# PSUM placement and reuse of the edge-count windows: six slots across the two psE banks, and the matching PE wait

A Trainium2 kernel in raw Bass, reviewed for correctness before it was run.

## The reference

~~~python
import numpy as np
import jax
import jax.numpy as jnp
def _softmax(x, axis=-1):
    return jax.nn.softmax(x, axis=axis)
def _gelu(x):
    return jax.nn.gelu(x, approximate=True)
def _silu(x):
    return jax.nn.silu(x)
def _sigmoid(x):
    return jax.nn.sigmoid(x)
def _layernorm(x, axis=-1, eps=1e-05):
    m = jnp.mean(x, axis=axis, keepdims=True)
    v = jnp.var(x, axis=axis, keepdims=True)
    return (x - m) / jnp.sqrt(v + eps)
def _scatter_add(tgt, idx, src, axis=0):
    return tgt.at[idx].add(src)
def _segment_sum(src, seg, n):
    return jax.ops.segment_sum(src, seg, n)
kernel_name = 'mk_gnn_resnorm_d2_gnn_r16_3ba587'
def setup_inputs(seed: int=0):
    np.random.seed(seed)
    _w = jnp.asarray
    def _rec_inputs():
        import jax
        import jax.numpy as jnp
        _gk = jax.random.key(seed)
        x = -0.0002117 + 1 * jax.random.normal(jax.random.fold_in(_gk, 1), (625, 512), jnp.float32)
        _s = jax.random.randint(jax.random.fold_in(_gk, 2), (10000,), 0, 625, jnp.int32)
        _d = jax.random.randint(jax.random.fold_in(_gk, 3), (10000,), 0, 625, jnp.int32)
        _loop = jnp.arange(625, dtype=jnp.int32)
        src = jnp.concatenate([_s, _d, _loop])
        dst = jnp.concatenate([_d, _s, _loop])
        _o = jnp.argsort(dst, stable=True)
        src = src[_o]
        dst = dst[_o]
        edge_type_2 = jax.random.randint(jax.random.fold_in(_gk, 12), (20625,), 0, 2, jnp.int32)
        return (x, src, dst, edge_type_2)
    x, src, dst, edge_type_2 = _rec_inputs()
    def _L0_gnn_setup():
        import jax, jax.numpy as jnp
        import numpy as np
        N = 3125
        E = 50000
        D = 512
        def _gcn_conv(x, edge_index, W, b):
            n = x.shape[0]
            xw = x @ W.T
            loop = jnp.arange(n, dtype=edge_index.dtype)
            row = jnp.concatenate([edge_index[0], loop])
            col = jnp.concatenate([edge_index[1], loop])
            deg = jax.ops.segment_sum(jnp.ones_like(row, dtype=xw.dtype), col, num_segments=n)
            dinv = jnp.where(deg > 0, jax.lax.rsqrt(deg), 0.0)
            norm = dinv[row] * dinv[col]
            msgs = norm[:, None] * xw[row]
            out = jax.ops.segment_sum(msgs, col, num_segments=n)
            return out + b
        def _batch_norm(h, gamma, beta, eps=1e-05):
            mean = jnp.mean(h, axis=0)
            var = jnp.var(h, axis=0)
            return (h - mean) * jax.lax.rsqrt(var + eps) * gamma + beta
        key = jax.random.key(seed)
        k1, k2, k3, k4, k5, k6 = jax.random.split(key, 6)
        x = jax.random.normal(k1, (N, D), dtype=jnp.float32)
        edge_index = jax.random.randint(k2, (2, E), 0, N, dtype=jnp.int64)
        W = jax.random.normal(k3, (D, D), dtype=jnp.float32) * (1.0 / np.sqrt(D))
        b = jnp.zeros((D,), dtype=jnp.float32)
        gamma = jnp.ones((D,), dtype=jnp.float32)
        beta = jnp.zeros((D,), dtype=jnp.float32)
        return {'x': x, 'edge_index': edge_index, 'W': W, 'b': b, 'gamma': gamma, 'beta': beta}
    _L0_gnn_all = _L0_gnn_setup()
    _L0_gnn_in = {k: v for k, v in _L0_gnn_all.items() if k in ('W', 'b', 'gamma', 'beta')}
    del _L0_gnn_all
    def _L1_gnn_setup():
        import jax, jax.numpy as jnp
        import numpy as np
        NUM_RELATIONS = 2
        NUM_BASES = 30
        HIDDEN = 512
        N_NODES = 625
        N_EDGES = 10000
        def rgcn_gate_layer(x, row, col, edge_type, basis, att, gate_w, root, bias):
            H = x.shape[1]
            w = jnp.einsum('rb,bio->rio', att, basis)
            x_j = x[col]
            msgs = []
            for r in range(NUM_RELATIONS):
                gate = jax.nn.sigmoid(x_j @ gate_w[r, :, 0])
                msgs.append(gate[:, None] * x_j @ w[r])
            msg = jnp.where((edge_type == 0)[:, None], msgs[0], msgs[1])
            agg = jax.ops.segment_sum(msg, row, num_segments=x.shape[0])
            return agg + x @ root + bias
        key = jax.random.key(seed)
        ks = jax.random.split(key, 16)
        H, R, B = (HIDDEN, NUM_RELATIONS, NUM_BASES)
        bound = 1.0 / np.sqrt(B * H)
        u = lambda k, shape: jax.random.uniform(k, shape, jnp.float32, -bound, bound)
        inp = {'x': jax.random.normal(ks[0], (N_NODES, H), jnp.float32), 'edge_index': jax.random.randint(ks[1], (2, N_EDGES), 0, N_NODES, jnp.int32), 'edge_type': jax.random.randint(ks[2], (N_EDGES,), 0, R, jnp.int32), 'basis1': u(ks[3], (B, H, H)), 'att1': u(ks[4], (R, B)), 'gate_w1': u(ks[5], (R, H, 1)), 'root1': u(ks[6], (H, H)), 'bias1': u(ks[7], (H,)), 'basis2': u(ks[8], (B, H, H)), 'att2': u(ks[9], (R, B)), 'gate_w2': u(ks[10], (R, H, 1)), 'root2': u(ks[11], (H, H)), 'bias2': u(ks[12], (H,))}
        return inp
    _L1_gnn_all = _L1_gnn_setup()
    _L1_gnn_in = {k: v for k, v in _L1_gnn_all.items() if k in ('basis1', 'att1', 'gate_w1', 'root1', 'bias1', 'basis2', 'att2', 'gate_w2', 'root2', 'bias2')}
    del _L1_gnn_all
    return {'x': x, 'src': src, 'dst': dst, 'edge_type_2': edge_type_2, 'L0_gnn_W': _L0_gnn_in['W'], 'L0_gnn_b': _L0_gnn_in['b'], 'L0_gnn_gamma': _L0_gnn_in['gamma'], 'L0_gnn_beta': _L0_gnn_in['beta'], 'L1_gnn_basis1': _L1_gnn_in['basis1'], 'L1_gnn_att1': _L1_gnn_in['att1'], 'L1_gnn_gate_w1': _L1_gnn_in['gate_w1'], 'L1_gnn_root1': _L1_gnn_in['root1'], 'L1_gnn_bias1': _L1_gnn_in['bias1'], 'L1_gnn_basis2': _L1_gnn_in['basis2'], 'L1_gnn_att2': _L1_gnn_in['att2'], 'L1_gnn_gate_w2': _L1_gnn_in['gate_w2'], 'L1_gnn_root2': _L1_gnn_in['root2'], 'L1_gnn_bias2': _L1_gnn_in['bias2']}
def reference(x, src, dst, edge_type_2, L0_gnn_W, L0_gnn_b, L0_gnn_gamma, L0_gnn_beta, L1_gnn_basis1, L1_gnn_att1, L1_gnn_gate_w1, L1_gnn_root1, L1_gnn_bias1, L1_gnn_basis2, L1_gnn_att2, L1_gnn_gate_w2, L1_gnn_root2, L1_gnn_bias2):
    import jax
    import jax.numpy as jnp
    def _L0_gnn_ref(x, edge_index, W, b, gamma, beta):
        import jax, jax.numpy as jnp
        import numpy as np
        N = 3125
        E = 50000
        D = 512
        def _gcn_conv(x, edge_index, W, b):
            n = x.shape[0]
            xw = x @ W.T
            loop = jnp.arange(n, dtype=edge_index.dtype)
            row = jnp.concatenate([edge_index[0], loop])
            col = jnp.concatenate([edge_index[1], loop])
            deg = jax.ops.segment_sum(jnp.ones_like(row, dtype=xw.dtype), col, num_segments=n)
            dinv = jnp.where(deg > 0, jax.lax.rsqrt(deg), 0.0)
            norm = dinv[row] * dinv[col]
            msgs = norm[:, None] * xw[row]
            out = jax.ops.segment_sum(msgs, col, num_segments=n)
            return out + b
        def _batch_norm(h, gamma, beta, eps=1e-05):
            mean = jnp.mean(h, axis=0)
            var = jnp.var(h, axis=0)
            return (h - mean) * jax.lax.rsqrt(var + eps) * gamma + beta
        identity = x
        h = _gcn_conv(x, edge_index, W, b)
        h = _batch_norm(h, gamma, beta)
        h = jax.nn.gelu(h, approximate=False)
        return h + identity
    def _L1_gnn_ref(x, edge_index, edge_type, basis1, att1, gate_w1, root1, bias1, basis2, att2, gate_w2, root2, bias2):
        import jax, jax.numpy as jnp
        import numpy as np
        NUM_RELATIONS = 2
        NUM_BASES = 30
        HIDDEN = 512
        N_NODES = 625
        N_EDGES = 10000
        def rgcn_gate_layer(x, row, col, edge_type, basis, att, gate_w, root, bias):
            H = x.shape[1]
            w = jnp.einsum('rb,bio->rio', att, basis)
            x_j = x[col]
            msgs = []
            for r in range(NUM_RELATIONS):
                gate = jax.nn.sigmoid(x_j @ gate_w[r, :, 0])
                msgs.append(gate[:, None] * x_j @ w[r])
            msg = jnp.where((edge_type == 0)[:, None], msgs[0], msgs[1])
            agg = jax.ops.segment_sum(msg, row, num_segments=x.shape[0])
            return agg + x @ root + bias
        row, col = (edge_index[0], edge_index[1])
        h = jax.nn.relu(rgcn_gate_layer(x, row, col, edge_type, basis1, att1, gate_w1, root1, bias1))
        out = rgcn_gate_layer(h, row, col, edge_type, basis2, att2, gate_w2, root2, bias2)
        return out
    edge_index = jnp.stack([src, dst])
    x = _layernorm(x + _L0_gnn_ref(x, edge_index, L0_gnn_W, L0_gnn_b, L0_gnn_gamma, L0_gnn_beta), axis=-1)
    x = _layernorm(x + _L1_gnn_ref(x, edge_index, edge_type_2, L1_gnn_basis1, L1_gnn_att1, L1_gnn_gate_w1, L1_gnn_root1, L1_gnn_bias1, L1_gnn_basis2, L1_gnn_att2, L1_gnn_gate_w2, L1_gnn_root2, L1_gnn_bias2), axis=-1)
    return x
_drawn_inputs = setup_inputs
def setup_inputs(seed=0):
    import zlib
    import numpy as np
    out = dict(_drawn_inputs(seed))
    spreads = {'L0_gnn_b': (0.0, 0.8), 'L0_gnn_gamma': (1.0, 0.2), 'L0_gnn_beta': (0.0, 0.1)}
    factors = {'L1_gnn_basis1': 8.0,
     'L1_gnn_att1': 8.0,
     'L1_gnn_gate_w1': 8.0,
     'L1_gnn_root1': 8.0,
     'L1_gnn_bias1': 8.0,
     'L1_gnn_basis2': 8.0,
     'L1_gnn_att2': 8.0,
     'L1_gnn_gate_w2': 8.0,
     'L1_gnn_root2': 7.223,
     'L1_gnn_bias2': 8.0}
    for name, (base, spread) in spreads.items():
        noise = np.random.default_rng([zlib.crc32(name.encode()), seed]).standard_normal(out[name].shape)
        drawn = base * np.exp(spread * noise) if base else spread * noise
        out[name] = jnp.asarray(drawn.astype(out[name].dtype))
    for name, factor in factors.items():
        out[name] = (out[name] * factor).astype(out[name].dtype)
    return out
~~~

## The kernel before

This version passed the check below.

Parts that the change does not touch are left out, as marked.

~~~python
import itertools
from contextlib import ExitStack
import numpy as np
import concourse.bass as bass
from concourse import mybir
F32 = mybir.dt.float32
F32R = mybir.dt.float32r
F16 = mybir.dt.float16
BF16 = mybir.dt.bfloat16
U16 = mybir.dt.uint16
I32 = mybir.dt.int32
ALU = mybir.AluOpType
ACT = mybir.ActivationFunctionType
AX = mybir.AxisListType
P = 128
N = 625
D = 512
E = 20625
NB = 30
R = 2
PC = 125
NC = N // PC
KC = D // P
N2 = N + 1
HALF = ((0, 320), (320, N2 - 320))
T = -(-E // P)
G = 6
NG = T // G
SG = 3
NW = T // SG
W = 16
WIN = R * W
BW = N - 1 + W
ROWS = T // 2
V_GATE, V_BIAS1, V_B, V_GAMMA, V_BETA, NV = 0, 2 * R, 2 * R + 1, 2 * R + 2, 2 * R + 3, 2 * R + 4
assert T == NG * G and T == 2 * ROWS and G == 2 * SG
KB = 16
MB = D // KB
CH = 8
SUB = 4
JB = MB // CH
BG = P // KB
RING = 4
OH = 3 * G
KEYS = NC * WIN
PLACES = PC + PC % 2
WBLK = 6
EPS = 1e-5
WIDE = PC // 16 * 16
SWAPPED = [i ^ 1 for i in range(32)]
FAR = 1024.0
ROUNDING = 1.5 * 2.0 ** 23
def gnn_block(nc, x, src, dst, etype, W0, b0, gamma, beta,
              basis1, att1, gate1, root1, bias1, basis2, att2, gate2, root2, bias2, out):
    ctx = ExitStack()
    def sem(name):
        return ctx.enter_context(nc.semaphore(name))
    def sb(name, shape, dt, scope=ctx):
        return scope.enter_context(nc.sbuf_tensor(name, shape, dt))
# ... lines 60 to 74 left out
    with ctx:
# ... lines 76 to 116 left out
        ident16 = sb("ident16", [P, P], BF16)
        iota_f = sb("iota_f", [P, KEYS], F16)
        ones_r = sb("ones_r", [PC, P], F32R)
        ones_f = sb("ones_f", [P, P], F32)
# ... lines 121 to 128 left out
        S = sb("S", [P, 2, 2, SUB, KB, R], F32)
# ... lines 130 to 143 left out
        psM = ctx.enter_context(nc.psum_tensor("psM", [P, 4, 512], F32))
        psE = ctx.enter_context(nc.psum_tensor("psE", [P, 2, 512], F32))
        psW = ctx.enter_context(nc.psum_tensor("psW", [P, 2, 512], F32))
# ... lines 147 to 170 left out
        key_ready, adj_used = sem("key_ready"), sem("adj_used")
        win_added = sem("win_added")
        in_turned = sem("in_turned")
        xw_ready = sem("xw_ready")
# ... lines 175 to 192 left out
        AHEAD_OF_ATT = 2
# ... lines 194 to 211 left out
        NBB = -(-NC * R * NC // 4)
        BB_STEPS = [[]] + [[b for b in (2 * i, 2 * i + 1) if b < NBB] for i in range(2 * KC - 1)]
# ... lines 214 to 224 left out
        EARLY = -(-HALF[0][1] // PC)
# ... lines 226 to 246 left out
        def bank(name):
            return psM[:, uses[name] % 4, :]
        def wait_full(eng, name):
            eng.wait_ge(main_full, uses[name] + 1)
        def release(ins, name, by):
            assert releaser[uses[name]] == by
            ins.then_inc(free_act if by == "act" else free_dve, 1)
        def wait_free(pe, name):
            before = uses[name] - 4
            if before >= 0:
                by = releaser[before]
                pe.wait_ge(free_act if by == "act" else free_dve, releaser[:before + 1].count(by))
        def natural(ap):
            return ap.rearrange("p (k m) -> p m k", k=2 * KB)
        def in_q(ap):
            return ap.rearrange("p (m k) -> p m k", k=2 * KB)
        def q_as_natural(ap):
            return ap.rearrange("p (m k) -> p k m", k=2 * KB)
        def as_natural(ap):
            return ap.rearrange("p (k m) -> p k m", k=2 * KB)
        def bases(q):
            first = min(BG * q, NB - BG)
            return slice(first, first + BG)
        def own(q):
            return BG * q - bases(q).start
        SUMMED = (1, 2, 3)
        AT_ORDER = (1, 0, 2, 3, 4)
        def at_sums(c):
            at = SUMMED.index(c) * BW
            return oh_key[0:PC].rearrange("p t k -> p (t k)").bitcast(U16)[:, at:at + N2]
        def wait_at(eng, c):
            if c in SUMMED:
                eng.wait_ge(at_from_sum, SUMMED.index(c) + 1)
            else:
                eng.wait_ge(at_ready, [a for a in range(NC) if a not in SUMMED].index(c) + 1)
        FIRST_IN = 21
        def turned_from(i):
            what, c = turned[i]
            n = slice(c * PC, (c + 1) * PC)
            if what == "xT":
                return xT[:, :, n], bank(turned[i])[:, 0:KC * PC].rearrange("p (k n) -> p k n", k=KC)
            return w0T[:, c, :], bank(turned[i])
        def w_block(L, kc):
            b = L * KC + kc
            return w03[:, b % WBLK] if b % WBLK < 4 else w45[:, b % WBLK - 4]
        TURN_AT = {2: (NC, NC + 1), 3: (NC + 2, NC + 3)}
        MERGE_AT = {17: 0}
        MORE_AT = 14
        LOW_AT = {19: 0}
        def edge_rows(eng, a, v, arrived):
            whole = E // (2 * P)
            eng.dma_start(rows_i[0:whole, a], v[0:whole * 2 * P].rearrange("(t h e) -> t h e", h=2, e=P)) \
                .then_inc(arrived, 16)
            eng.dma_start(rows_i[whole:ROWS, a].rearrange("t h e -> t (h e)")[:, 0:E - whole * 2 * P],
                          v[whole * 2 * P:E].rearrange("(t e) -> t e", t=1)).then_inc(arrived, 16)
        block = ctx.enter_context(nc.Block())
        @block.sync
        def _(sp):
            sp.wait_ge(rows_set, 3)
            edge_rows(sp, 1, dst, dst_in)
            for p in (slice(0, WIDE), slice(WIDE, PC)):
                sp.dma_start(xs[p], x.rearrange("(c p) o -> p c o", p=PC)[p]).then_inc(x_in, 16)
            for j in range(JB):
                sp.dma_start(w0_raw[32 * j:32 * j + 32], W0.rearrange("(k c j) o -> j k c o", k=2 * KB, c=KC)[j]) \
                    .then_inc(w0_in, 16)
            def load(n):
                L, c, q = n // (CH * SUB), n // SUB % CH, n % SUB
                if n >= RING:
                    sp.wait_ge(basis_used, n - RING + 1)
                rows = (basis1, basis2)[L][bases(q)].rearrange("b (k h c j) o -> c h (b k) (j o)", k=KB, h=2, c=KC)
                sp.dma_start(ring[:, n % RING].rearrange("p j o -> p (j o)"), rows[c // 2, c % 2]) \
                    .then_inc(basis_in[n % RING], 16)
            for n in range(2 * CH * SUB):
                load(n)
                if n == RING - 1:
                    for row, vec in ((V_GATE, gate1[:, :, 0]), (V_GATE + R, gate2[:, :, 0]), (V_BIAS1, bias1.unsqueeze(0)),
                                     (V_B, b0.unsqueeze(0)), (V_GAMMA, gamma.unsqueeze(0)), (V_BETA, beta.unsqueeze(0))):
                        sp.dma_start(vec_rows[row:row + vec.shape[0], :], vec).then_inc(vec_in, 16)
            for c in range(NC):
                sp.wait_ge(o_ready, c + 1)
                for p in (slice(0, WIDE), slice(WIDE, PC)):
                    sp.dma_start(out.rearrange("(c p) o -> p c o", p=PC)[p, c], xs[p, c]).then_inc(out_done, 16)
            sp.wait_ge(out_done, 16 * 2 * NC)
        @block.gpsimd
        def _(pool):
            chained = [0]
            def link(ins):
                chained[0] += 1
                ins.then_inc(pchain, 1)
                pool.wait_ge(pchain, chained[0])
            at = E % P
            for a, value in enumerate((-1, N - 1, 0)):
                nc.gpsimd.memset(rows_i[64:ROWS, a, 1, at:], value).then_inc(rows_set, 1)
            pool.wait_ge(rows_set, 3)
            link(nc.gpsimd.memset(ident[:], 0.0))
            nc.gpsimd.affine_select(out=ident[:], in_=ident[:], compare_op=ALU.not_equal, fill=1.0, base=0,
                                    pattern=[[-1, P]], channel_multiplier=1).then_inc(consts, 1)
            nc.gpsimd.iota(iota_f[:], pattern=[[1, KEYS]], base=0, channel_multiplier=0,
                           allow_small_or_imprecise_dtypes=True).then_inc(consts, 1)
            nc.gpsimd.memset(mhalf[:], -0.5).then_inc(consts, 1)
# ... lines 347 to 352 left out
            link(nc.gpsimd.tensor_tensor(gmm[0:1, 2, :], gmm[0:1, 1, :], gmm[0:1, 0, :], ALU.subtract))
            link(nc.gpsimd.tensor_scalar(gmm[0:1, 2, :], gmm[0:1, 2, :], -(W - 1) / 2.0, 1.0 / W, ALU.add, ALU.mult))
            link(nc.gpsimd.tensor_scalar(gmm[0:1, 2, :], gmm[0:1, 2, :], ROUNDING, ROUNDING, ALU.add, ALU.subtract))
            n = NW
            while n > 1:
                link(nc.gpsimd.tensor_tensor(gmm[0:1, 2, 0:n // 2], gmm[0:1, 2, 0:n // 2], gmm[0:1, 2, n - n // 2:n], ALU.add))
                n -= n // 2
            link(nc.gpsimd.tensor_scalar(more_f[:], gmm[0:1, 2, 0:1], float(N // W), None, ALU.min))
# ... lines 361 to 403 left out
            for c in range(NC):
                pool.wait_ge(var_ready, KC + NC + 1 + c)
                inverse_root(lrs[:, c:c + 1], 1)
        @block.tensor
        def _(pe):
            last = [None]
            def mm3(o, l_hi, l_lo, r_hi, r_lo, start, stop):
                nc.tensor.matmul(o, l_hi, r_hi, start=start, stop=False)
                nc.tensor.matmul(o, l_hi, r_lo, start=False, stop=False)
                last[0] = nc.tensor.matmul(o, l_lo, r_hi, start=False, stop=stop)
            def done():
                last[0].then_inc(main_full, 1)
            def basis_part(n):
# ... lines 417 to 425 left out
                for j in range(JB):
                    m = nc.tensor.matmul(psW[32 * j:32 * j + 32, cc % 2, :],
                                         S[:, cc % 2, cc // CH, q].rearrange("p k r -> p (k r)"),
                                         ring[:, n % RING, j, :], start=(q == 0), stop=(q == SUB - 1))
# ... lines 430 to 437 left out
            def edges_turned(name, a):
                wait_free(pe, name)
                for h in range(2):
                    last[0] = nc.tensor.transpose(bank(name)[:, h:T:2], rows_f[:, a, h, :],
                                                  ident[0:ROWS, 0:ROWS])
                done()
# ... lines 444 to 446 left out
            for i, h in itertools.product(range(2), range(2)):
                last[0] = nc.tensor.transpose(bank("minmax")[0:1, i * T + h:(i + 1) * T:2], mm[:, i, h:h + 1],
                                              ident[0:ROWS, 0:ROWS])
            done()
# ... lines 451 to 453 left out
            edges_turned("etype", 2)
            def turn(i):
                what, c = turned[i]
                pe.wait_ge(x_in if what == "xT" else w0_in, 32 if what == "xT" else 16 * JB)
                wait_free(pe, (what, c))
                for k in range(KC):
                    if what == "xT":
                        last[0] = nc.tensor.transpose(bank(("xT", c))[:, k * PC:(k + 1) * PC],
                                                      xs[:, c, k * P:(k + 1) * P], ident[0:PC, 0:PC])
                    else:
                        last[0] = nc.tensor.transpose(bank(("w0T", c))[:, k * P:(k + 1) * P],
                                                      w0_raw[:, k, c * P:(c + 1) * P], ident[:])
                done()
            def xw_part(i):
                c, k = i // KC, i % KC
                n = slice(c * PC, (c + 1) * PC)
                pe.wait_ge(in_turned, NC + 1 + k if c == 0 else NC + KC)
                if k == 0:
                    wait_free(pe, ("xw", c))
                last[0] = nc.tensor.matmul(bank(("xw", c))[0:PC, :], xT[:, k, n], w0T[:, k], start=(k == 0), stop=(k == KC - 1))
                if k == KC - 1:
                    done()
            pe.wait_ge(base_ready, 1)
            wait_free(pe, "base")
            last[0] = nc.tensor.matmul(bank("base")[:, 0:NW], ones_f[0:1, :], gmm[0:1, 0, :], start=True, stop=True)
            done()
            for i in range(AHEAD_OF_ATT):
                turn(i)
            pe.wait_ge(att_in, 16 * 2)
            pe.wait_ge(spread_ready, SUB + 1)
            wait_free(pe, "att")
            for q in range(SUB):
                last[0] = nc.tensor.matmul(bank("att")[:, 2 * R * q:2 * R * (q + 1)],
                                           spread[:, q * P:(q + 1) * P],
                                           att_t[:].rearrange("p l r -> p (l r)"), start=True, stop=True)
            done()
            steps_done = [0]
            def xw_upto(n):
                for i in range(steps_done[0], n):
                    xw_part(i)
                steps_done[0] = max(steps_done[0], n)
            for i in range(AHEAD_OF_ATT, NC):
                turn(i)
            for g in range(NG):
                pe.wait_ge(key_ready, g + 1)
                if g >= 2:
                    pe.wait_ge(win_added, 2 * (g - 1))
                for j in range(G):
                    t = g * G + j
                    at = j // SG * KEYS
                    nc.tensor.matmul(psE[0:PC, g % 2, at:at + KEYS], oh_src[:, g % 3, j * P:j * P + PC],
                                     oh_key[:, t % OH, :], start=(j % SG == 0), stop=(j % SG == SG - 1)) \
                        .then_inc(adj_used, 1)
                for i in TURN_AT.get(g, ()):
                    turn(i)
                xw_upto(3 * (g - 1) // 4)
                basis_upto(7 * g // 10 - 2)
            pe.wait_ge(rounds_ready, 1)
            more = nc.values_load(more_i[0:1, 0:1], engines=[mybir.EngineType.PE], min_val=0, max_val=N // W)
            with pe.If(more > 0):
                with pe.Fori(0, more) as r:
                    with pe.Fori(0, T) as t:
                        pe.wait_ge(gen_ready, r * T + t + 1)
                        nc.tensor.matmul(psE[0:PC, 0, 0:KEYS], oh_src[:, 0, 0:PC], oh_key[:, 0, :],
                                         start=True, stop=True).then_inc(gen_used, 1)
            xw_upto(NC * KC)
            wait_free(pe, "deg")
            for s in AT_ORDER:
                wait_at(pe, s)
                for c in range(NC):
                    last[0] = nc.tensor.matmul(bank("deg")[0:PC, 2 * c:2 * c + 2], AT[:, s, c * PC:(c + 1) * PC],
                                               ones_r[:, 0:2], start=(s == AT_ORDER[0] and c == 0),
                                               stop=(s == AT_ORDER[-1] and c == NC - 1), skip_group_check=True)
                if s == AT_ORDER[1]:
                    basis_upto(17)
            done()
            pe.wait_ge(vec_permuted, 1)
            wait_free(pe, "vec")
            for k in range(KC):
                last[0] = nc.tensor.transpose(bank("vec")[:, k * NV:(k + 1) * NV], vec_rows_q[:, k * P:(k + 1) * P],
                                              ident[0:NV, 0:NV])
            done()
            basis_upto(19)
            def aggregate0(f, halves):
                for h in halves:
                    wait_free(pe, ("agg0", f, h))
                for s in range(NC):
                    pe.wait_ge(z_ready, s + 1)
                    for h in halves:
                        a, n = HALF[h]
                        for i in range(2):
                            last[0] = nc.tensor.matmul(bank(("agg0", f, h))[:, 0:n], z[:, i, s, f * P:(f + 1) * P],
                                                       AT[:, s, a:a + n], start=(s == 0 and i == 0),
                                                       stop=(s == NC - 1 and i == 1))
                        if s == NC - 1:
                            done()
            def counts_turned(step):
                for b in BB_STEPS[step]:
                    wait_free(pe, ("bb", b))
                    o = bank(("bb", b)).bitcast(BF16)
                    for i, q in enumerate(range(4 * b, min(4 * b + 4, NC * R * NC))):
                        d, t, s = q // (R * NC), q // NC % R, q % NC
                        last[0] = nc.tensor.transpose(o[0:PC, i * P:i * P + PC],
                                                      B[:, s, t, d * PC:(d + 1) * PC].bitcast(BF16),
                                                      ident16[0:PC, 0:PC])
# ... lines 559 to 561 left out
            for i, (c0, c1) in enumerate(((0, 4), (4, NC))):
                wait_free(pe, ("dinv", i))
                for c in range(c0, c1):
                    last[0] = nc.tensor.matmul(bank(("dinv", i))[:, (c - c0) * PC:(c - c0 + 1) * PC],
                                               ones_f[0:PC, :], diag[:, c, :], start=True, stop=True)
                done()
# ... lines 568 to 576 left out
            for c in range(NC):
                pe.wait_ge(gelu_done, KC)
                wait_free(pe, ("g", c))
                for f in range(KC):
                    last[0] = nc.tensor.transpose(bank(("g", c))[0:PC, f * P:(f + 1) * P],
                                                  hf[:, f, c * PC:(c + 1) * PC], ident[:])
                done()
            basis_upto(33)
            def x1_turned(c):
                pe.wait_ge(x1_ready, c + 1)
                wait_free(pe, ("x1T", c))
                for k in range(KC):
                    last[0] = nc.tensor.transpose(bank(("x1T", c))[:, k * PC:(k + 1) * PC],
                                                  xs[:, c, k * P:(k + 1) * P], ident[0:PC, 0:PC])
                done()
# ... lines 592 to 606 left out
            def gates_and_z(L):
                if L == 0:
                    pe.wait_ge(gw_ready, 1)
                for h, (a, n) in enumerate(HALF):
# ... lines 611 to 613 left out
                    for k in range(KC):
                        for i in range(2):
                            last[0] = nc.tensor.matmul(bank(("gate_rows", L, h))[0:2 * R, 0:n],
                                                       gw_hl[:, L, k].rearrange("p i r -> p (i r)"),
                                                       hlT[:, i, k, a:a + n], start=(k + i == 0),
# ... lines 619 to 621 left out
                for c in range(NC):
                    n = slice(c * PC, (c + 1) * PC)
                    for r in range(R):
# ... lines 625 to 630 left out
                        if (c, r) == (0, 0):
                            pe.wait_ge(gate_rows_ready, 2 * (L + 1))
                            wait_free(pe, ("gate", L))
                            for d in range(NC):
                                last[0] = nc.tensor.matmul(bank(("gate", L))[0:PC, R * d:R * d + R],
                                                           gate_rows[:, d * PC:(d + 1) * PC], pair_sum[:],
                                                           start=True, stop=True)
# ... lines 638 to 641 left out
            for h, (a, n) in enumerate(HALF):
                for f in range(KC):
                    wait_free(pe, ("h", f, h))
                    for d in range(NC):
                        if f == 0 and h == 0:
                            pe.wait_ge(zg_ready, R * (d + 1))
                        for r in range(R):
                            at = (d * R + r) * N + a
                            for i in range(2):
                                last[0] = nc.tensor.matmul(bank(("h", f, h))[:, 0:n], zg[:, i, d, r, f * P:(f + 1) * P],
                                                           BB[:, at:at + n], start=(d + r + i == 0),
                                                           stop=(d == NC - 1 and r + i == 2))
                    done()
                    basis_upto((57, 59, 59, 61, 61, 63, 63, 63)[KC * h + f])
            gates_and_z(1)
            for c in range(NC):
# ... lines 658 to 664 left out
                for d in range(NC):
                    if c == 0:
                        pe.wait_ge(zg_ready, R * NC + R * (d + 1))
                    for r in range(R):
                        at = (d * R + r) * N + c * PC
                        for i in range(2):
                            last[0] = nc.tensor.matmul(bank(("out", c))[0:PC, :], BB[:, at:at + PC], zg[:, i, d, r, :],
                                                       start=False, stop=(d == NC - 1 and r + i == 2))
                done()
        @block.scalar
        def _(act):
# ... lines 676 to 717 left out
            def turned_out(i):
                wait_full(act, turned[i])
                to, ps = turned_from(i)
                nc.scalar.activation(to, ps, ACT.Copy).then_inc(free_act, 1)
                act.wait_ge(free_act, releaser[:uses[turned[i]] + 1].count("act"))
                act.sem_inc(in_turned, 1)
# ... lines 724 to 837 left out
        def _(dve):
# ... lines 839 to 846 left out
            v.tensor_copy(ones_r[:], ones_f[0:PC, :])
            v.tensor_reduce(mask_h[:], ident[:].rearrange("p (j k h) -> p h j k", j=JB, h=2), AX.XY, ALU.add)
            v.tensor_reduce(mask_k[:], ident[:].rearrange("p (b k) -> p k b", k=KB), AX.X, ALU.add)
            v.tensor_reduce(pair_sum[:], ident[0:2 * R, 0:2 * R].rearrange("p (i r) -> p r i", r=R), AX.X, ALU.add)
            for q in range(SUB):
                if own(q):
# ... lines 853 to 863 left out
            for i, op in enumerate((ALU.min, ALU.max)):
                last = v.tensor_reduce(gmm[0:1, i, :], bank("minmax")[0:1, i * T:(i + 1) * T]
                                       .rearrange("p (g t) -> p g t", t=SG), AX.X, op)
            link(last)
            dve.sem_inc(free_dve, 1)
# ... lines 869 to 871 left out
            wait_full(dve, "src")
            link(v.tensor_scalar(chunk[:], bank("src")[:, 0:T], -float(PC // 2), 1.0 / PC, ALU.add, ALU.mult))
            link(v.tensor_scalar(chunk[:], chunk[:], ROUNDING, ROUNDING, ALU.add, ALU.subtract))
            link(v.scalar_tensor_tensor(out=place_pairs[:], in0=chunk[:].unsqueeze(2).broadcast_to(shape), scalar=-float(PC),
                                        in1=bank("src")[:, 0:T].unsqueeze(2).broadcast_to(shape),
                                        op0=ALU.mult, op1=ALU.add))
            dve.sem_inc(free_dve, 1)
            wait_full(dve, "etype")
            link(v.tensor_scalar(edgeT[:, 2, :], bank("etype")[:, 0:T], 0.0, W / FAR, ALU.not_equal, ALU.mult))
            dve.sem_inc(free_dve, 1)
            link(v.scalar_tensor_tensor(out=edgeT[:, 2, :], in0=chunk[:], scalar=WIN / FAR, in1=edgeT[:, 2, :],
                                        op0=ALU.mult, op1=ALU.add))
            dve.wait_ge(dst_turned, 1)
            wait_full(dve, "base")
            link(v.tensor_tensor(key2[:].rearrange("p (g t) -> p g t", t=SG),
                                 edgeT[:, 1, :].rearrange("p (g t) -> p g t", t=SG),
                                 bank("base")[:, 0:NW].unsqueeze(2).broadcast_to([P, NW, SG]), ALU.subtract))
            dve.sem_inc(free_dve, 1)
            link(v.scalar_tensor_tensor(out=key[:], in0=key2[:], scalar=float(W), in1=edgeT[:, 2, :],
                                        op0=ALU.is_ge, op1=ALU.add))
            link(v.scalar_tensor_tensor(out=key_pairs[:], in0=key[:].unsqueeze(2).broadcast_to(shape), scalar=FAR,
                                        in1=key2[:].unsqueeze(2).broadcast_to(shape), op0=ALU.mult, op1=ALU.add))
            def build_S():
                wait_full(dve, "att")
                att = bank("att")[:, 0:2 * R * SUB].rearrange("p (q l r) -> p l q r", q=SUB, l=2)
                shape = [P, 2, SUB, KB]
                for i, r in itertools.product(range(2), range(R)):
                    last = v.tensor_tensor(S[:, i, :, :, :, r], mask_k[:].unsqueeze(1).unsqueeze(1).broadcast_to(shape),
                                           att[:, :, :, (i + r) % R].unsqueeze(3).broadcast_to(shape), ALU.mult)
                link(last)
                dve.sem_inc(free_dve, 1)
                dve.sem_inc(ident_in, 1)
            def w_merge(pp):
                w_merge_first(pp)
                w_merge_rest(pp)
            def w_merge_first(pp):
                dve.wait_ge(w_half, R * (pp + 1))
                dve.wait_ge(basis_used, SUB * (2 * pp + 2))
                dve.wait_ge(w_hi, R * pp)
                dve.wait_ge(w_lo, R * pp)
                v.scalar_tensor_tensor(out=both[:, 0, :], in0=psW[:, 1, :], scalar=mask_h[:, 1:2], in1=half[:, 0, :],
                                       op0=ALU.mult, op1=ALU.add).then_inc(w_both, 1)
            def w_merge_rest(pp):
                link(v.scalar_tensor_tensor(out=half[:, 1, :], in0=psW[:, 1, :], scalar=mask_h[:, 0:1],
                                            in1=half[:, 1, :], op0=ALU.mult, op1=ALU.add))
                link(v.stream_shuffle(both[:, 1, :], half[:, 1, :], SWAPPED))
                dve.sem_inc(w_both, 1)
                dve.sem_inc(w_merged, 1)
            def w_low(pp):
                for r in range(R):
                    dve.wait_ge(w_hi, R * pp + r + 1)
                    block_w = w_block(pp // KC, pp % KC)
                    lo, full, hi = block_w[:, r, 1, :], both[:, r, :], block_w[:, r, 0, :].bitcast(F32)
                    if pp < KC:
                        lo, full, hi = in_q(lo), natural(full), in_q(hi)
                    v.tensor_tensor(lo, full, hi, ALU.subtract).then_inc(w_lo, 1)
            def window_at(w):
                return nc.values_load(base_i[0:1, w:w + 1], engines=[mybir.EngineType.DVE], min_val=0, max_val=N - 1)
            def add_window(w, at):
                g, h = w // 2, w % 2
                if h == 0:
                    dve.wait_ge(adj_used, G * (g + 1))
                if w:
                    dve.wait_ge(win_added, w)
                to = B[:, :, :, bass.ds(at, W)]
                v.tensor_tensor(to, to, psE[0:PC, g % 2, h * KEYS:(h + 1) * KEYS]
                                .rearrange("p (c t w) -> p c t w", c=NC, t=R), ALU.add).then_inc(win_added, 1)
            def one_hots(out, pairs, first, n, width):
                pair = iota_f[:, 0:width].rearrange("p (k i) -> p k i", i=2)
                shape = [P, n, width // 2, 2]
                return v.tensor_tensor(out, pair.unsqueeze(1).broadcast_to(shape),
                                       pairs[:, first:first + n].unsqueeze(2).broadcast_to(shape), ALU.is_equal)
            late = []
            for g in range(NG):
                if g >= 3:
                    dve.wait_ge(adj_used, G * (g - 2))
                src = oh_src[:, g % 3].rearrange("p (t e) -> p t e", t=G)[:, :, 0:PLACES]
                one_hots(src.rearrange("p t (k i) -> p t k i", i=2), place_pairs, g * G, G, PLACES)
                at = [window_at(2 * (g - 2))] if g >= 2 else []
                one_hots(oh_key[:, g * G % OH:g * G % OH + G].rearrange("p t (k i) -> p t k i", i=2), key_pairs, g * G, G, KEYS) \
                    .then_inc(key_ready, 1)
                if g >= 2:
                    at.append(window_at(2 * (g - 2) + 1))
                if g == 0:
                    v.tensor_copy(base_i[:], gmm[0:1, 0, :])
                    build_S()
                    dve.wait_ge(b_zero, NC)
                for i, w in enumerate(range(2 * (g - 2), 2 * (g - 1)) if g >= 2 else ()):
                    add_window(w, at[i])
                if g in MERGE_AT:
                    w_merge(MERGE_AT[g])
                if g in LOW_AT:
                    w_low(LOW_AT[g])
                if g == MORE_AT:
                    dve.wait_ge(rounds_ready, 1)
                    more = nc.values_load(more_i[0:1, 0:1], engines=[mybir.EngineType.DVE], min_val=0, max_val=N // W)
                if g >= NG - 4:
                    late.append(window_at(NW - NG + g))
            for i, w in enumerate(range(NW - 4, NW)):
                add_window(w, late[i])
            dve.wait_ge(win_added, NW)
            with dve.If(more > 0):
                ROUND = 9
                v.tensor_copy(tile_f[:].rearrange("p (g t) -> p g t", t=SG),
                              gmm[0:1, 0, :].unsqueeze(2).broadcast_to([1, NW, SG])).then_inc(round_step, 1)
                dve.wait_ge(round_step, 1)
                with dve.Fori(0, more) as r:
                    steps = (
                        lambda: v.tensor_scalar(key2[:], key2[:], float(W), None, ALU.subtract),
                        lambda: v.tensor_scalar(key[:], key2[:], float(W), 1000.0, ALU.is_ge, ALU.mult),
                        lambda: v.tensor_scalar(beyond[:], key2[:], 0.0, 1000.0, ALU.is_lt, ALU.mult),
                        lambda: v.tensor_tensor(key[:], key[:], beyond[:], ALU.add),
                        lambda: v.tensor_tensor(key[:], key[:], key2[:], ALU.add),
                        lambda: v.scalar_tensor_tensor(out=key[:], in0=edgeT[:, 2, :], scalar=FAR, in1=key[:],
                                                       op0=ALU.mult, op1=ALU.add),
                        lambda: v.tensor_copy(edgeT[:, 0, :], place_pairs[:, :, 0]),
                        lambda: v.tensor_scalar(tile_f[:], tile_f[:], float(W), float(N - 1), ALU.add, ALU.min),
                        lambda: v.tensor_copy(tile_i[:], tile_f[:]))
                    for i, step in enumerate(steps):
# ... lines 991 to 993 left out
                    with dve.Fori(0, T) as t:
                        dve.wait_ge(round_step, (r + 1) * ROUND + 1)
                        v.tensor_scalar(oh_src[:, 0, 0:P], iota_f[:, 0:P], edgeT[:, 0, bass.ds(t, 1)], None, ALU.is_equal)
                        v.tensor_scalar(oh_key[:, 0, :], iota_f[:, 0:KEYS], key[:, bass.ds(t, 1)], None,
                                        ALU.is_equal).then_inc(gen_ready, 1)
                        at = nc.values_load(tile_i[0:1, bass.ds(t, 1)], engines=[mybir.EngineType.DVE], min_val=0,
                                            max_val=N - 1)
                        to = B[:, :, :, bass.ds(at, W)]
                        dve.wait_ge(gen_used, r * T + t + 1)
                        v.tensor_tensor(to, to, psE[0:PC, 0, 0:NC * WIN]
                                        .rearrange("p (c t w) -> p c t w", c=NC, t=R), ALU.add).then_inc(gen_added, 1)
                        dve.wait_ge(gen_added, r * T + t + 1)
            def counts_of(c):
                sums = at_sums(c) if c in SUMMED else AT[:, c]
                v.tensor_tensor(sums, B[:, c, 0, 0:N2], B[:, c, 1, 0:N2], ALU.add) \
                    .then_inc(at_sum if c in SUMMED else at_ready, 1)
            for c in (1, 2, 0, 3, 4):
# ... lines 1011 to 1024 left out
            def bn_finish(f):
# ... lines 1026 to 1028 left out
                link(v.tensor_tensor(bn[:, 3, e], bn[:, 3, e], bn[:, 0, e], ALU.mult))
                v.tensor_tensor(bn[:, 1, e], bn[:, 3, e], vecT[:, f, V_BETA:V_BETA + 1], ALU.add).then_inc(bn_ready, 1)
            for f in range(KC):
                e = slice(f, f + 1)
# ... lines 1033 to 1041 left out
                link(v.bn_aggr(bag[:, f, :], bst[:, f].rearrange("p h s -> p (h s)")))
                v.tensor_scalar(bn[:, 2, e], bag[:, f, 1:2], EPS, None, ALU.add).then_inc(var_ready, 1)
                if f == 0:
                    dve.wait_ge(vec_ready, 1)
                link(v.tensor_tensor(bn[:, 3, e], bag[:, f, 0:1], vecT[:, f, V_B:V_B + 1], ALU.add))
                link(v.tensor_tensor(bn[:, 3, e], vecT[:, f, V_B:V_B + 1], bn[:, 3, e], ALU.subtract))
                if f == 1:
# ... lines 1049 to 1055 left out
            def variance(c):
                v.tensor_scalar(lrs[:, c:c + 1], lag[:, c, 1:2], EPS, None, ALU.add).then_inc(var_ready, 1)
            def normalise(c, full, ready):
                dve.wait_ge(rstd_ready, KC + NC + 1 + c)
                v.tensor_scalar(xs[:, c, :], full, lag[:, c, 0:1], lrs[:, c:c + 1], ALU.subtract, ALU.mult) \
                    .then_inc(ready, 1)
            def residual_sum(c):
                wait_full(dve, ("g", c))
                link(v.scalar_tensor_tensor(out=in_q(x_sum[:, c, :]), in0=natural(xs[:, c, :]), scalar=2.0,
                                            in1=in_q(bank(("g", c))[0:PC, :]), op0=ALU.mult, op1=ALU.add))
                dve.sem_inc(free_dve, 1)
            residual_sum(0)
# ... lines 1068 to 1124 left out
            for h, (a, n) in enumerate(HALF):
                n = min(n, N - a)
                for f in range(KC):
                    i = KC * h + f
                    wait_full(dve, ("h", f, h))
                    t = r1T[:, f, a:a + n]
                    link(v.tensor_tensor(t, t, bank(("h", f, h))[:, 0:n], ALU.add))
                    dve.sem_inc(free_dve, 1)
                    dve.sem_inc(h_sum, 1)
# ... lines 1134 to 1157 left out
_INS = ["x", "src", "dst", "edge_type_2", "L0_gnn_W", "L0_gnn_b", "L0_gnn_gamma", "L0_gnn_beta",
        "L1_gnn_basis1", "L1_gnn_att1", "L1_gnn_gate_w1", "L1_gnn_root1", "L1_gnn_bias1",
        "L1_gnn_basis2", "L1_gnn_att2", "L1_gnn_gate_w2", "L1_gnn_root2", "L1_gnn_bias2"]
def kernel(**inputs):
# ... lines 1162 to 1165 left out
    for name in _INS:
        a = np.ascontiguousarray(inputs[name])
        arrays[f"in_{name}_dram"] = a
        args.append(nc.dram_tensor(f"in_{name}_dram", a.shape, mybir.dt.from_np(a.dtype), kind="ExternalInput").ap())
    out = nc.dram_tensor("out_0_dram", (N, D), F32, kind="ExternalOutput").ap()
# ... lines 1171 to 1174 left out
~~~

## The change

The edge-count matmuls fill 160-column windows in `psE`, and the Vector engine adds each window into `B`. Before, each bank held the two windows of one group, so the PE had to wait for the adds of group g-2 before it wrote group g. The new helper `counted(w)` packs three windows per bank, six in all, which uses 480 of each bank's 512 columns. The PE's wait is relaxed to match, so it can run a group further ahead of the Vector engine's adds.

~~~diff
--- before.py
+++ after.py
@@ -288,8 +288,11 @@
             return w0T[:, c, :], bank(turned[i])
         def w_block(L, kc):
             b = L * KC + kc
             return w03[:, b % WBLK] if b % WBLK < 4 else w45[:, b % WBLK - 4]
+        EROOM = 3
+        def counted(w):
+            return psE[0:PC, w // EROOM % 2, w % EROOM * KEYS:(w % EROOM + 1) * KEYS]
         TURN_AT = {2: (NC, NC + 1), 3: (NC + 2, NC + 3)}
         MERGE_AT = {17: 0}
         MORE_AT = 14
         LOW_AT = {19: 0}
@@ -495,14 +498,13 @@
             for i in range(AHEAD_OF_ATT, NC):
                 turn(i)
             for g in range(NG):
                 pe.wait_ge(key_ready, g + 1)
-                if g >= 2:
-                    pe.wait_ge(win_added, 2 * (g - 1))
+                if g >= EROOM:
+                    pe.wait_ge(win_added, 2 * (g - EROOM + 1))
                 for j in range(G):
                     t = g * G + j
-                    at = j // SG * KEYS
-                    nc.tensor.matmul(psE[0:PC, g % 2, at:at + KEYS], oh_src[:, g % 3, j * P:j * P + PC],
+                    nc.tensor.matmul(counted(t // SG), oh_src[:, g % 3, j * P:j * P + PC],
                                      oh_key[:, t % OH, :], start=(j % SG == 0), stop=(j % SG == SG - 1)) \
                         .then_inc(adj_used, 1)
                 for i in TURN_AT.get(g, ()):
                     turn(i)
@@ -933,10 +935,10 @@
                     dve.wait_ge(adj_used, G * (g + 1))
                 if w:
                     dve.wait_ge(win_added, w)
                 to = B[:, :, :, bass.ds(at, W)]
-                v.tensor_tensor(to, to, psE[0:PC, g % 2, h * KEYS:(h + 1) * KEYS]
-                                .rearrange("p (c t w) -> p c t w", c=NC, t=R), ALU.add).then_inc(win_added, 1)
+                v.tensor_tensor(to, to, counted(w).rearrange("p (c t w) -> p c t w", c=NC, t=R), ALU.add) \
+                    .then_inc(win_added, 1)
             def one_hots(out, pairs, first, n, width):
                 pair = iota_f[:, 0:width].rearrange("p (k i) -> p k i", i=2)
                 shape = [P, n, width // 2, 2]
                 return v.tensor_tensor(out, pair.unsqueeze(1).broadcast_to(shape),
~~~

## The check

The check is the build for the chip, then a run in the instruction-level simulator with its race detector on. The run must end, and the outputs must be finite and agree with the reference within bounds. The ways it can end:

A. it passes
B. a data race: two accesses to the same memory (SBUF, PSUM or DRAM) that nothing orders, a PSUM bank conflict among them
C. a semaphore race: a wait that different increments can meet, or an increment or clear that is not ordered with a wait and can change what the wait sees
D. deadlock or hang: instructions wait on each other for ever, whether the build finds the cycle, the simulator stops, or the run times out
E. NaN or inf turns up in an output or on the way
F. wrong values: finite, but they differ from the reference by more than the check allows
G. a read of memory that was never written or still holds another tile's data, or an access out of bounds
H. the build refuses the kernel: no space, an operand or instruction that the hardware rules do not allow, or a check of the builder such as low-precision accumulation
I. the chip stops the program with an error

## The review, before the run

**Sizes.** `KEYS` = 5 · 32 = 160. `T` = 162, `NG` = 27 and `NW` = 54. Three windows take 480 of 512 fp32 columns, so no matmul output crosses a bank. Both sides now address through `counted`, with `t // SG` on the PE and `w` on the Vector engine. The indices agree, and the `[PC, 160]` slice fits the `p (c t w)` view.

**Slot reuse by address.** Window w sits in slot w % 6. Group g writes windows 2g and 2g+1, whose slots last held 2g-6 and 2g-5. `pe.wait_ge(win_added, 2 * (g - EROOM + 1))` asks for 2g-4 adds, so windows 0 to 2g-5 have been added. That is exact. Groups 0 to 2 use fresh slots. No byte of `psE` is overwritten before it is read.

**Data ready.** `add_window` waits for `adj_used >= G * (g + 1)` at the even window, which covers both windows of the group. This is safe.

**Written bits.** Each window's first matmul has `start=True` and clears the bits of the whole bank. The windows accumulate one after another on the PE, so no open group loses its bits. The data of finished windows stay. The old layout already relied on this.

**Deadlock.** The only changed wait is weaker than before (2g-4 instead of 2g-2), so no new cycle can form.

**Semaphores.** `win_added` is raised only by the Vector engine, and each add waits for the previous one. `adj_used` in this loop is raised only by the PE, in order. Neither wait can be met by a stray increment.

**One-hot buffers.** `oh_src[:, g % 3]` and the 18 slots of `oh_key` are still guarded by `dve.wait_ge(adj_used, G * (g - 2))`. They are unchanged and safe.

**The extra-rounds branch.** It writes `psE` bank 0 only after `gen_ready`, which follows `dve.wait_ge(win_added, NW)`. This is safe.

**Banks: the place that deserves the least trust.** The old code gave group g the whole bank `g % 2` and waited for every add of group g-2. The PE therefore never wrote a bank that the Vector engine might be reading. The new code keeps slots apart but not banks, since window w lives in bank (w // 3) % 2.

Take g = 3. In trip 3 the Vector engine raises `key_ready` to 4, and only then calls `add_window(2)` and `add_window(3)`. The PE needs `key_ready >= 4` and `win_added >= 2`, and the second was met by trip 2. It can then write windows 6 and 7, both in bank 0. Meanwhile the Vector engine reads window 2, also in bank 0. Nothing orders these two accesses. The old wait, `win_added >= 4`, did.

At g = 4 the PE writes windows 8 (bank 0) and 9 (bank 1), while the Vector engine reads 4 and 5, both in bank 1. Window 9 conflicts. At g = 5 the writes are to bank 1 and the reads from bank 0, which is clean. The pattern repeats every three groups.

There is an even earlier unordered pair. Window 2 is written in group 1 into bank 0, and `add_window(0)` reads bank 0 after only `adj_used >= 6`. That wait covers just the matmuls of group 0.

All accesses use partitions 0 to 124, so they share quadrants as well. The Trainium skill's PSUM page says that a TensorE write and a VectorE read in the same bank and quadrant at once raise a collision, even at disjoint columns, and that the hardware does not arbitrate.

This is also likely in time, not only in order. The event that releases the PE, `key_ready`, comes just before the adds in the Vector queue, and the first add's own waits are normally already met.

**Numerics.** The same counts are summed, so the values are unaffected apart from the collision.

Chances: A 8%, B 86%, C 1%, D 1%, E 0.5%, F 1.5%, G 0.5%, H 0.5%, I 1%.

Forecast: B

## The result

The version failed with a data race.

~~~text
PsumBankConflict: PSUM bank conflict (core 0): DVE READ(psE) and the earlier PE WRITE(psE) both use PSUM bank 4, partitions 0-31, and nothing orders them: the earlier instruction is PE instruction #44 and engine DVE is only synchronized with PE instructions through #41. Two engines may not access one 2048-byte PSUM bank within the same 32-partition quadrant at the same time, reads included and whether or not their bytes overlap (here partitions 0-124 on PE and 0-124 on DVE): the bank is one single-ported RAM per partition and the hardware does not arbitrate. On trn2 the NEFF runs to completion and NRT reports TRAINIUM_NC_ERROR_TYPE_PSUM_COLLISION (NRT_EXEC_COMPLETED_WITH_ERR, code 1004), a colliding read can return corrupted data and a colliding Activation or DVE write is mostly dropped; measured for every pairing of a PE write, an Activation read or write and a DVE read or write in one block, clean across quadrants and across banks. Order the two with a semaphore wait, or put them on different banks. (neuron-cc's scheduler fences such pairs, in a pass concourse does not run; Tile serializes the accesses to each PSUM bank.)
Prior Instruction I-406 :  PE Matmult out=[dt.float32@psE_set+320:[[1024, 125], [1, 160]]] in=[dt.float16@oh_key_set+1280:[[2880, 128], [1, 160]], dt.float16@oh_src_set+1024:[[2304, 128], [1, 125]]] start_tensor_calc=False stop_tensor_calc=True tile_size=(128, 128) tile_position=(0, 0)  update:S[adj_used]++1
Current Instruction I-2528 : DVE TensorTensor out=[dt.uint16@B_set:R[DVE_tmp_2531][[6400, 125], [640, 10], [1, 16]]] in=[dt.uint16@B_set:R[DVE_tmp_2531][[6400, 125], [640, 10], [1, 16]], dt.float32@psE_set:[[1024, 125], [1, 160]]] op=AluOpType.add  update:S[win_added]++1
~~~

## Why

The new helper packs three windows into each of the two `psE` banks:

`return psE[0:PC, w // EROOM % 2, w % EROOM * KEYS:(w % EROOM + 1) * KEYS]`

A PE group still writes two windows, so groups and banks no longer line up. Windows 0, 1 and 2 share bank 0, but window 2 belongs to group 1. The waits still count windows and groups.

**The reported pair.** The matmul writes `psE_set+320`, which is 2 · 160, the third slot of the first bank. Its source operand at +1024 is 768 + 256, so `g % 3` is 1 and `j` is 2. Its key operand at +1280 is 8 · 160, so `t % OH` is 8. That allows t = 8, 26, 44 and so on.

The instruction number settles it. The PE code printed before the loop issues 2 etype transposes, 4 for minmax, 1 for base, 20 for the five turns and 4 for att, which is 31. With t = 26 the number would be at least 58, so #44 is t = 8, the last matmul of window 2. Two more `edges_turned` calls in the lines left out would make 35 and put t = 8 at exactly #44.

The Vector instruction reads `psE_set` at offset 0 and is synchronised through #41, three matmuls earlier, t = 5. That is window 0's add, after `dve.wait_ge(adj_used, G * (g + 1))` with g = 0, which means six increments. Nothing makes it wait for t = 6 to 8, and the PE's group 1 has no `win_added` wait. The two accesses share PSUM bank 4, which is `psE`'s first bank if `psM` takes banks 0 to 3, and they share all quadrants.

**The same fault elsewhere.** `if g >= EROOM:` with `2 * (g - EROOM + 1)` protects slots only. Group 3 may write windows 6 and 7 in bank 0 after two adds, while window 2 in that bank is still to be read. The old wait at g = 3 asked for four adds.

**Why the old version passed.** Group g owned bank `g % 2`. A Vector read waited for all of that group's matmuls, and group g+2 waited for both adds. Every use of a bank was therefore ordered against the next.

**Smallest repair (not run).** Set `EROOM = 2`. For w = 2g + h the helper then gives bank `g % 2` and slot h. The PE wait becomes `g >= 2` with `2 * (g - 1)`. These are the addresses and waits of the version that passed, so this is a cure. It gives up the extra lead.

Restoring only the old PE wait would not be enough. Window 0's add would still be unordered with window 2's matmuls in group 1, where neither version has the PE wait on `win_added`. Keeping three windows per bank needs order in both directions. One way is for the Vector engine to wait for a whole bank of nine matmuls, and for the PE to wait for all three adds before it starts that bank again (not run). A third bank is not free, since `psM`, `psE` and `psW` hold 4 + 2 + 2 banks.

The `t // SG` indexing, the window width and the `adj_used` increments have nothing to do with the fault.

The printed message names one conflict, so the later pairs rest on reading the code. Whether the reported pair overlapped in time is not shown. The message says only that nothing orders it.

## On a chip

Yes, wherever the two accesses meet in time: the Trainium skill's PSUM page reports a TensorE write and a VectorE read in one bank and quadrant as an unarbitrated collision even at disjoint columns, with status 1004 and mostly wrong data in the read. The wrong reads would be added into the counts in `B`. The group 3 pair looks more exposed than the reported one, because `key_ready` releases the PE just before the adds; that rests on the code and was not run.

## The review in hindsight

The review chose the right letter and the right place. The deciding step was "The new code keeps slots apart but not banks", followed by listing which bank each group writes and reads. It also named the very pair the tool printed: window 2, written in group 1, against `add_window(0)`, which is ordered only after `adj_used >= 6`.

It leaves one small gap. It calls g = 5 "clean", but that compares only group 5's writes with that trip's adds. Window 6's add waits for `adj_used >= 24`, which covers t = 0 to 23. Window 8, written at t = 24 to 26, lies in the same bank 0 and is unordered with that add. The review had already given this pattern for windows 0 and 2, and did not carry it to the later trips. The forecast is unaffected.

## What to carry to other kernels

When PSUM slots are packed more tightly, check order per bank and 32-partition quadrant, not only per slot. A wait that protects the bytes of a slot need not order the accesses to its neighbours in the same bank. List for each trip which bank the PE writes and which the Vector engine may be reading, and look in both directions: the writer running ahead of an old read, and a read that waits only for its own group while the next group fills the rest of the bank.
